# A change to a kernel

A Trainium2 kernel in raw Bass. Each change is traced through the code before it is run; then its result is given, and at the end why.

## The inputs

From the reference program:

~~~python
kernel_name = 'mk_macaron_d1_jaxref_r4_16e6c2'
_drawn_inputs = setup_inputs
def setup_inputs(seed: int=0):
    np.random.seed(seed)
    _w = jnp.asarray
    def _L0_attn_setup():
        import jax, jax.numpy as jnp
        import numpy as np
        B, T, C = (4, 1024, 256)
        H = 16
        LS = 64
        EPS = 1e-06
        def rmsnorm(x, w):
            xf = x.astype(jnp.float32)
            y = xf * jax.lax.rsqrt(jnp.mean(xf * xf, axis=-1, keepdims=True) + EPS)
            return y.astype(x.dtype) * w
        key = jax.random.key(seed)
        k1, k2, k3 = jax.random.split(key, 3)
        x = jax.random.normal(k1, (B, T, C), dtype=jnp.float32)
        w_qkv = jax.random.normal(k2, (C, 3 * C), dtype=jnp.float32) * (1.0 / np.sqrt(C))
        ln_w = jnp.ones((C,), dtype=jnp.float32)
        w_proj = jax.random.normal(k3, (C, C), dtype=jnp.float32) * (1.0 / np.sqrt(C))
        return {'x': x, 'w_qkv': w_qkv, 'ln_w': ln_w, 'w_proj': w_proj}
    _L0_attn_in = _L0_attn_setup()
    def _L0_ffn_setup():
        import jax, jax.numpy as jnp
        import numpy as np
        B, S, H = (4, 512, 256)
        E, K = (8, 2)
        I_R, I_S = (4 * H, 8 * H)
        CAP_FACTOR = 1.25
        SCALE = 1.0
        key = jax.random.key(seed)
        ks = jax.random.split(key, 9)
        std = 0.02
        return {'x': jax.random.normal(ks[0], (B, S, H), jnp.float32), 'router_w': std * jax.random.normal(ks[1], (E, H), jnp.float32), 'rg': std * jax.random.normal(ks[2], (E, H, I_R), jnp.float32), 'ru': std * jax.random.normal(ks[3], (E, H, I_R), jnp.float32), 'rd': std * jax.random.normal(ks[4], (E, I_R, H), jnp.float32), 'sg': std * jax.random.normal(ks[5], (H, I_S), jnp.float32), 'su': std * jax.random.normal(ks[6], (H, I_S), jnp.float32), 'sd': std * jax.random.normal(ks[7], (I_S, H), jnp.float32)}
    _L0_ffn_in = _L0_ffn_setup()
    _d = {'L0_attn_x': _L0_attn_in['x'], 'L0_attn_w_qkv': _L0_attn_in['w_qkv'], 'L0_attn_ln_w': _L0_attn_in['ln_w'], 'L0_attn_w_proj': _L0_attn_in['w_proj'], 'L0_ffn_router_w': _L0_ffn_in['router_w'], 'L0_ffn_rg': _L0_ffn_in['rg'], 'L0_ffn_ru': _L0_ffn_in['ru'], 'L0_ffn_rd': _L0_ffn_in['rd'], 'L0_ffn_sg': _L0_ffn_in['sg'], 'L0_ffn_su': _L0_ffn_in['su'], 'L0_ffn_sd': _L0_ffn_in['sd']}
    _x0 = _d['L0_attn_x']
    _d['L0_attn_x'] = jax.random.normal(jax.random.fold_in(jax.random.key(seed), 1), (2, 2048, 256), dtype=_x0.dtype)
    del _x0
    return _d
def setup_inputs(seed=0):
    import zlib
    import numpy as np
    out = dict(_drawn_inputs(seed))
    spreads = {'L0_attn_ln_w': (1.0, 0.2)}
    factors = {'L0_ffn_router_w': 3.758, 'L0_ffn_rg': 3.293, 'L0_ffn_ru': 3.254, 'L0_ffn_rd': 3.248}
    for name, (base, spread) in spreads.items():
        noise = np.random.default_rng([zlib.crc32(name.encode()), seed]).standard_normal(out[name].shape)
        drawn = base * np.exp(spread * noise) if base else spread * noise
        out[name] = jnp.asarray(drawn.astype(out[name].dtype))
    for name, factor in factors.items():
        out[name] = (out[name] * factor).astype(out[name].dtype)
    return out
~~~

## The kernel

This version passes the check below. Parts that the changes do not touch are left out, as marked.

~~~python
import math
from contextlib import ExitStack
import concourse.bass as bass
from concourse import mybir
F32 = mybir.dt.float32
F32R = mybir.dt.float32r
I32 = mybir.dt.int32
ALU = mybir.AluOpType
ACT = mybir.ActivationFunctionType
AX = mybir.AxisListType.X
P = 128
LN_EPS = 1e-5
# ... lines 13 to 15 left out
GROUP = 64
HD = 16
def wait(eng, semaphore, value):
    if value > 0:
        eng.wait_ge(semaphore, value)
def program(nc, x_in, w_qkv, ln_w, w_proj, router_w, rg, ru, rd, sg, su, sd, out):
    B, S, C = x_in.shape
    T = B * S
    E = router_w.shape[0]
    I = rg.shape[2]
# ... lines 26 to 28 left out
    KC = C // P
# ... lines 30 to 33 left out
    SB = 512
# ... lines 35 to 38 left out
    NH = C // HD
    assert C == 256 and KC == 2 and I == 1024 and SU == 2 and NCH == 8 and EBLOCK == (384, 256) and NB == 8
    PIECE = 2 * KC * P + C
    HALF_PIECE = PIECE // 2
    ROW = C + 1 + E
    UNITS = SU + E
# ... lines 45 to 51 stand in the diff
    with ExitStack() as ctx:
        def dram(name, shape, dt):
            return nc.dram_tensor(name, shape, dt, kind="Internal").ap()
        def sb(name, shape, dt, on=ctx):
            return on.enter_context(nc.sbuf_tensor(name, shape, dt))
        def psum(name, shape):
# ... lines 58 to 62 left out
        heads_d = dram("heads_d", [2, 2, PAIRS, PARTS, HD, C], F32)
# ... lines 64 to 75 left out
        causal = sb("causal", [P, GROUP], F32)
# ... lines 77 to 120 left out
        zh = sb("zh", [P, 2, KC, SB], F32R)
        zl = sb("zl", [P, 2, KC, SB], F32R)
        sg_s = sb("sg_s", [P, 2, SB], F32)
        h_s = sb("h_s", [P, 2, SB], F32)
        hh = sb("hh", [P, 2, SB], F32R)
        hl = sb("hl", [P, 2, SB], F32R)
# ... lines 127 to 129 left out
        w0 = sb("w0", [P, 2, NCH, PIECE], F32R, ffn_mem)
        xr = sb("xr", [P, 2, MAXT, ROW], F32, ffn_mem)
        eo = sb("eo", [P, 2, MAXT, C], F32, ffn_mem)
        ffn_mem.close()
        att = ExitStack()
        aw = sb("aw", [P, 2, KC, 4 * C], F32R, att)
# ... lines 136 to 143 stand in the diff
        vv = sb("vv", [P, VDEEP, NH // 2, 2, 64], F32R, att)
        azn = sb("azn", [P, C], F32, att)
        azh = sb("azh", [P, KC, P], F32R, att)
        azl = sb("azl", [P, KC, P], F32R, att)
        qk = sb("qk", [P, 2, C], F32, att)
        p_s = sb("p_s", [P, NH, GROUP], F32, att)
        smax = sb("smax", [P, NH], F32, att)
        ph = sb("ph", [P, NH // 2, P], F32R, att)
        pl = sb("pl", [P, NH // 2, P], F32R, att)
        den_a = sb("den_a", [P, NH], F32, att)
        rden = sb("rden", [P, NH], F32, att)
        y_s = sb("y_s", [P, C], F32, att)
        yh = sb("yh", [P, KC, P], F32R, att)
        yl = sb("yl", [P, KC, P], F32R, att)
        ssq = sb("ssq", [P, 2], F32, att)
        spare = sb("spare", [P, 1], F32, att)
        qke = sb("qke", [P, 2], F32, att)
        qkr = sb("qkr", [P, 2], F32, att)
        ast = sb("ast", [P, 6], F32, att)
        amv = sb("amv", [P, 2, 2], F32, att)
        ave = sb("ave", [P, 2], F32, att)
        ard = sb("ard", [P, 2], F32, att)
        att.close()
# ... lines 167 to 171 left out
        up_p = [gate_up_p[:, 1, :], quad[:, 1, :]]
        names = """const x_l0 x_l1 gate_full silu_done up_full h_done hh_done down_done hl_done hl_fused h_last hh_last hl_last down_last added_last
            warm x_first ln_first ln_late first_rows first_t first_zh
            eo_done shared_added misc_full misc_free st_in0 st_in1 first_in0 first_in1 first_in2 first_in3 wh_done wh_half wl_done
            ln_st ln_a ln_b ln_c ln_v ln_r ln_m ln_var ln_rstd ln_z zh_done zsv0 zsv1 zin0 zin1 r_in rt rt_in rt_mask rt_gap rt_exp
            rt_slot rt_rows scat0 scat1 xr_in0 xr_in1 meta_done
# ... lines 178 to 184 stand in the diff
        FIRST_COUNT = [48, 48, 80, 80]
        FIRST_GROUP = [0, 1, 2, 2, 3, 3, 3, 3]
        FIRST_AT = {0: 2, 1: 4, 2: 6}
        first_bank = lambda h: misc[:, h, :].rearrange("p (k c) -> p k c", k=KC)
        first_half = lambda h: slice(h * SB // 2, (h + 1) * SB // 2)
        x_l = [sm["x_l0"], sm["x_l1"]]
        zsv = [sm["zsv0"], sm["zsv1"]]
        zin = [sm["zin0"], sm["zin1"]]
        st_in = [sm["st_in0"], sm["st_in1"]]
        scat = [sm["scat0"], sm["scat1"]]
        xr_in = [sm["xr_in0"], sm["xr_in1"]]
        sadd = [sm["sadd0"], sm["sadd1"]]
        y_sv = [sm["y_sv0"], sm["y_sv1"]]
        xs_in = [sm["xs_in0"], sm["xs_in1"]]
# ... lines 199 to 206 stand in the diff
            return FB * f + PH[phase] + b
        def chunk(f, phase, b, c):
            return NCH * blk(f, phase, b) + c
        BEHIND = 2
        LAST = chunk(1, "s1", NB - 1, NCH - 1)
        last_half = lambda h: slice(h * SB // 2, (h + 1) * SB // 2)
        def block_steps(k):
            return {"stats": (k - 2, 3), "var0": (k - 2, 4), "var1": (k - 2, 5), "rows": (k - 1, 1), "T": (k - 1, 2), "R": (k - 1, 3),
# ... lines 215 to 218 left out
        STEPS_OF[0][1] = {"stats": (0, 2), "var0": (0, 2), "var1": (0, 3), "rows": (0, 4), "T": (0, 5), "R": (0, 6), "route0": (0, 6),
                          "route1": (0, 7), "route2": (1, 0), "M": (1, 1), "route3": (1, 1), "route4": (1, 2)}
        STEPS_OF[0][2].update(stats=(0, 5), var0=(0, 6), var1=(0, 7))
# ... lines 222 to 266 left out
        LAG = {"stats": 4, "z": 5, "keys": 6, "probs": 7, "out": 8}
# ... lines 268 to 292 left out
        def _(pe):
# ... lines 294 to 300 left out
            def gate(n, z, c, buf, ncol):
                w = W[buf]
                wait(pe, sm["silu_done"], bank_before(n) + 1)
# ... lines 304 to 306 left out
            def up(n, z, c, buf, ncol):
                w = W[buf]
                wait(pe, sm["h_done"], bank_before(n) + 1)
# ... lines 310 to 313 left out
            def out_free(f, phase, b):
                if phase == "e" and b > 1:
                    pe.wait_ge(sm["eo_done"], NEB * f + b - 1)
                elif phase == "e" and b == 1:
                    pe.wait_ge(sm["misc_free"], use[(f, "M", NB - 1)] + 1)
                elif phase == "s1" and b == 0:
                    pe.wait_ge(sm["eo_done"], NEB * f + NEB - 1)
                else:
                    prev = before(phase, b)
                    wait(pe, sm["shared_added"], shared_count(f, *prev) if prev else 2 * NB * f)
# ... lines 324 to 341 left out
            def prep_transposes(f, b):
                m = use[(f, "T", "s0", b)]
                pe.wait_ge(sm["ln_z"], NB * f + b + 1)
                wait(pe, sm["misc_free"], m)
# ... lines 346 to 349 left out
            def row_transposes(f, b, k):
                par = b % 2
                pe.wait_ge(xr_in[par], 16 * (XB * f + b // 2 + 1))
                pe.wait_ge(sm["misc_free"], use[(f, "T", "e", b, k)])
# ... lines 354 to 356 left out
            def router_product(f, b):
                pe.wait_ge(sm["misc_free"], use[(f, "R", "s0", b)])
# ... lines 359 to 367 left out
            def route_product(f, k):
# ... lines 369 to 371 left out
                pe.wait_ge(sm["misc_free"], use[(f, "M", k)])
# ... lines 373 to 375 left out
            def ready(f, phase, b):
                if phase == "s0":
                    pe.wait_ge(sm["misc_free"], use[(f, "T", "s0", b)] + 1)
                elif phase == "e":
                    pe.wait_ge(sm["misc_free"], use[(f, "T", "e", b, KC - 1)] + 1)
# ... lines 381 to 402 left out
            def blocks(f, phase, todo):
                for b in todo:
                    ncol = EBLOCK[b % 2] if phase == "e" else SB
# ... lines 406 to 425 left out
            def z_transpose(t, uses):
                pe.wait_ge(sm["a_zn"], t + 1)
                wait(pe, sm["a_pl"], t - 2)
                if uses:
                    pe.wait_ge(sm["misc_free"], max(uses) + 1)
# ... lines 431 to 435 left out
                for k in range(KC):
                    last = pe.transpose(quad[:, 1, k * P:(k + 1) * P], y_s[:, k * P:(k + 1) * P], ident[:, :])
                last.then_inc(sm["a_yt"], 1)
            def project(t):
                pe.wait_ge(sm["a_yl"], t + 1)
# ... lines 441 to 463 stand in the diff
                        last = pe.transpose(misc[:, 0, o:o + P], qk[:, j, k * P:(k + 1) * P], ident[:, :])
# ... lines 465 to 471 stand in the diff
                    pe.wait_ge(sm["misc_free"], max(uses) + 1)
                for j in range(NH // 2):
                    last = pe.transpose(misc[:, j // 4, (j % 4) * P:(j % 4 + 1) * P],
# ... lines 475 to 486 stand in the diff
                    o = (j % 4) * P
                    for g, rows in ((1, P), (0, GROUP + 2)):
                        own = slice(GROUP * g, GROUP * g + GROUP)
                        at = (4 * (2 * (j // 4) + g) + j % 4) * P - GROUP * g
                        last = pe.matmul(quad[0:rows, j // 4, o:o + P].rearrange("p (r c) -> p r c", r=2),
# ... lines 492 to 503 stand in the diff
                    o = (j % 4) * P
                    pe.matmul(quad[:, j // 4, o:o + P], ph[:, j, :], vv[:, q, j, :, :].rearrange("p a c -> p (a c)"), start=True, stop=False)
                    last = pe.matmul(quad[:, j // 4, o:o + 64], pl[:, j, :], vv[:, q, j, 0, :], start=False, stop=True)
                last.then_inc(sm["a_y"], 1)
            def uses_by(f, b, c):
                return [u for (uf, *key), u in use.items() if uf == f and key[0] in "TRM" and key[1] != "e"
                        and STEPS_OF[f][key[-1]][key[0]] < (b, c)]
            def fused_step(s):
                f, phase, b, c = fused_chunk(s)
                z, keys, probs, out, ahead = (tile_at(s, stage) for stage in ("z", "keys", "probs", "out", "stats"))
# ... lines 514 to 516 left out
                uses = uses_by(pf, pb, c)
# ... lines 518 to 521 left out
                gate(n, b % 2, c, buf, SB)
# ... lines 523 to 526 left out
                if probs is not None:
                    prob_transposes(probs, z, uses)
                if out is not None:
                    project(out)
                if z is not None:
                    qkv(z, out)
                up(n, b % 2, c, buf, SB)
                if not early_down:
                    down_of(*chunk_before(f, phase, b, c))
# ... lines 536 to 542 stand in the diff
                    up(n + 1, b % 2, c + 1, buf, SB)
                if any(block_at(pf, step, pb, c) is not None for step in ("T", "R", "M")):
                    wait(pe, sm["a_pl"], probs + 1 if probs is not None else upto(s, -LAG["probs"]))
                    wait(pe, sm["a_qkl"], upto(s, 1 - LAG["z"]))
                    prep(pf, pb, c)
# ... lines 548 to 554 stand in the diff
                assert all(block_at(pf, step, pb, c + 1) is None for step in ("T", "R", "M"))
                if ahead is not None:
                    z_transpose(ahead, uses_by(pf, pb, c + 1))
            def fused():
# ... lines 559 to 565 stand in the diff
            def idle_products(n):
                for _ in range(n):
                    pe.matmul(out_p[:, 1, :], ones[:, :], hh[:, 1, :], start=True, stop=True)
            def first_transposes():
                for j in range(BT):
                    pe.wait_ge(*((sm["first_rows"], j + 1) if j < BT - 1 else (sm["ln_z"], 1)))
                    for k in range(KC):
                        o = k * SB // 2 + j % 2 * P
# ... lines 574 to 582 left out
            pe.wait_ge(sm["pool_const"], POOL_CONSTS)
# ... lines 584 to 601 left out
        def _(act):
            def prep_high(f, b):
                act.wait_ge(sm["misc_full"], use[(f, "T", "s0", b)] + 1)
                wait(act, sm["up_full"], NCH * (blk(f, "s0", b) - 1))
                wait(act, zsv[b % 2], 32 * (NB // 2 * f + b // 2))
# ... lines 607 to 615 left out
            def piece_high(f, u, j):
# ... lines 617 to 620 left out
                elif u == 0:
# ... lines 622 to 631 left out
            def silu(n, ncol):
                act.wait_ge(sm["gate_full"], n + 1)
                wait(act, sm["h_done"], n - 1)
                nc.scalar.activation(sg_s[:, n % 2, 0:ncol], gate_p[bank_of(n)][:, 0:ncol], ACT.Silu).then_inc(sm["silu_done"], 1)
            def h_high(n, ncol):
                if n == LAST:
                    act.wait_ge(sm["down_done"], n - 1)
                    for h in range(2):
                        act.wait_ge(sm["h_last"], h + 1)
                        nc.scalar.copy(hh[:, n % 2, last_half(h)], h_s[:, n % 2, last_half(h)]).then_inc(sm["hh_last"], 1)
                    return
                act.wait_ge(sm["h_done"], n + 1)
                wait(act, sm["down_done"], n - 1)
                nc.scalar.copy(hh[:, n % 2, 0:ncol], h_s[:, n % 2, 0:ncol]).then_inc(sm["hh_done"], 1)
# ... lines 646 to 653 left out
            def blocks(f, phase, todo):
                for b in todo:
                    ncol = EBLOCK[b % 2] if phase == "e" else SB
                    for c in range(NCH):
# ... lines 658 to 664 left out
                        h_high(n, ncol)
# ... lines 666 to 669 left out
                        elif phase == "e":
# ... lines 671 to 680 left out
            def values_high(t):
                act.wait_ge(sm["a_v"], t + 1)
                wait(act, sm["a_y"], t + 1 - VDEEP)
                for g in range(2):
                    for r in range(2):
                        src = quad[64 * g:64 * g + 64, 1, 0:C].rearrange("p (j r d) -> p j r d", r=2, d=HD)[:, :, r, :]
                        o = 32 * g + HD * r
                        last = nc.scalar.copy(vv[64 * r:64 * r + 64, t % VDEEP, :, 0, o:o + HD], src)
                last.then_inc(sm["a_vh"], 1)
            def fused_step(s):
                f, phase, b, c = fused_chunk(s)
                z, keys, probs, out, ahead = (tile_at(s, stage) for stage in ("z", "keys", "probs", "out", "stats"))
# ... lines 693 to 695 left out
                if out is not None:
                    act.wait_ge(sm["a_yt"], out + 1)
                    wait(act, sm["a_x"], out)
                    nc.scalar.copy(yh[:, :, :], chunks(quad[:, 1, 0:C])).then_inc(sm["a_yh"], 1)
                silu(n, SB)
                if probs is not None:
                    act.wait_ge(sm["a_pt"], probs + 1)
                    wait(act, sm["a_y"], probs)
                    nc.scalar.copy(ph[:, :, :], pairs).then_inc(sm["a_ph"], 1)
                if z is not None:
                    act.wait_ge(sm["a_qk"], z + 1)
                    wait(act, sm["a_qke"], z)
                    wait(act, sm["a_qkt"], z)
                    for j in range(2):
                        nc.scalar.activation(qk[:, j, :], quad[:, 0, j * C:(j + 1) * C], ACT.Square,
                                             accum_out=ssq[:, j:j + 1]).then_inc(sm["a_sq"], 1)
                    values_high(z)
                h_high(n, SB)
                silu(n + 1, SB)
                if z is not None:
                    heads_high(z)
# ... lines 717 to 731 stand in the diff
            def fused():
                for s in range(FSTEPS):
                    if s == 2:
# ... lines 735 to 741 stand in the diff
            act.wait_ge(sm["r_in"], 16 * KC)
            nc.scalar.copy(router[:, :, 0, :], router_s[:, :, :]).then_inc(sm["rt_in"], 1)
            for h, done in ((0, "first_zh"), (1, "zh_done")):
                act.wait_ge(sm["misc_full" if h else "first_t"], 1)
                nc.scalar.copy(zh[:, 0, :, first_half(h)], first_bank(h)).then_inc(sm[done], 1)
            first_high(1)
# ... lines 748 to 754 left out
        def _(dve):
# ... lines 756 to 790 left out
            def ln_rows(f, b):
                dve.wait_ge(sm["ln_rstd"], NB * f + b + 1)
                wait(dve, scat[b % 2], BT * TOPK * 16 * (NB // 2 * f + b // 2))
# ... lines 794 to 798 left out
            def prep_low(f, b):
                dve.wait_ge(sm["zh_done"], (NB + KC * NEB) * f + b + 1)
                v.tensor_tensor(zl[:, b % 2, :, :], misc[:, :, :], zh[:, b % 2, :, :], ALU.subtract).then_inc(sm["misc_free"], 1)
            def row_low(f, b, k):
                dve.wait_ge(sm["zh_done"], (NB + KC * NEB) * f + NB + KC * b + k + 1)
                ncol = EBLOCK[b % 2]
                v.tensor_tensor(zl[:, b % 2, k, 0:ncol], misc[:, 0, 0:ncol], zh[:, b % 2, k, 0:ncol],
                                ALU.subtract).then_inc(sm["misc_free"], 1)
            def meta(f, b):
                par, q, n = b % 2, b % 4, ETILES[b % 2]
                dve.wait_ge(xr_in[par], 16 * (XB * f + b // 2 + 1))
                wait(dve, sadd[par], SADD[par] * (XB * f + b // 2 - 1))
# ... lines 811 to 813 left out
            def logits(f, b):
                dve.wait_ge(sm["misc_full"], use[(f, "R", "s0", b)] + 1)
                both = misc[:, 0, 0:2 * BT * E].rearrange("p (t a e) -> p t e a", a=2, e=E)
                v.tensor_reduce(lg[:, :, :], both, AX, ALU.add).then_inc(sm["misc_free"], 1)
# ... lines 818 to 824 left out
            def expert_row(f, b, j):
# ... lines 826 to 828 left out
                wait(dve, sadd[par], SADD[par] * (XB * f + b // 2))
# ... lines 830 to 862 left out
            def first_best(values, best, chosen):
                then(v.tensor_reduce(best[:, :], values[:, :, :], AX, ALU.max))
                then(TT(pick[:, :, :], values[:, :, :], over_experts(best), ALU.is_equal))
# ... lines 866 to 868 left out
            def route0(f, k):
                dve.wait_ge(sm["misc_free"], use[(f, "R", "s0", k)] + 1)
# ... lines 871 to 887 left out
            def route3(f, k):
                dve.wait_ge(sm["misc_full"], use[(f, "M", k)] + 1)
                at = misc[:, 0, 0:BT * E].rearrange("p (e t) -> p t e", t=BT)
                then(TS(over[:, :, :], at, float(CAP), FAR, ALU.is_ge, ALU.mult))
                TT(pos[:, :, :], over[:, :, :], at, ALU.add).then_inc(sm["misc_free"], 1)
            def route_slots(f, k):
                dve.wait_ge(sm["misc_free"], use[(f, "M", k)] + 1)
# ... lines 895 to 911 left out
            def h_product(n, ncol):
                dve.wait_ge(sm["silu_done"], n + 1)
                dve.wait_ge(sm["up_full"], n + 1)
                if in_fused(n - 2):
                    wait_hl(dve, n - 2)
                v.tensor_tensor(h_s[:, n % 2, 0:ncol], up_p[bank_of(n)][:, 0:ncol], sg_s[:, n % 2, 0:ncol], ALU.mult).then_inc(sm["h_done"], 1)
# ... lines 918 to 936 left out
            def prep_others(f, b, c):
                for step, run in (("route0", route0), ("route1", route1), ("route2", route2), ("route3", route_slots), ("route4", route4),
                                  ("rows", ln_rows), ("stats", ln_stats), ("var0", ln_var0), ("var1", ln_var1)):
# ... lines 940 to 949 left out
            def blocks(f, phase, todo):
                for b in todo:
                    ncol = EBLOCK[b % 2] if phase == "e" else SB
                    prev = before(phase, b)
                    for c in range(NCH):
# ... lines 955 to 961 left out
                        h_product(n, ncol)
# ... lines 963 to 970 left out
                        if phase == "s0":
# ... lines 972 to 976 left out
                            elif n == 1:
                                route1(0, 0)
                                first_low(4)
                            elif n <= 4:
                                first_low(n + 3)
                            prep(f, b, c)
                        elif phase == "e":
# ... lines 984 to 989 left out
                        elif b == 0 and 1 <= c <= ETILES[1]:
                            expert_row(f, NEB - 1, c - 1)
            def fused_low(n):
                dve.wait_ge(sm["hh_done"], n + 1)
                v.tensor_tensor(hl[:, n % 2, :], h_s[:, n % 2, :], hh[:, n % 2, :], ALU.subtract).then_inc(sm["hl_fused"], 1)
            chunks = lambda ap: ap.rearrange("p (k c) -> p k c", k=KC)
            pairs = misc[:, :, :].rearrange("p b (j c) -> p (b j) c", c=P)
            def stats(t):
                m = t % 2
                dve.wait_ge(sm["shared_added"], shared_count(0, "s1", t // BT))
                v.bn_stats(ast[:, :], xtile(t)).then_inc(sm["av"], 1)
                dve.wait_ge(sm["av"], 3 * t + 1)
                v.bn_aggr(amv[:, m, :], ast[:, :]).then_inc(sm["av"], 1)
                dve.wait_ge(sm["av"], 3 * t + 2)
                v.tensor_scalar(ave[:, m:m + 1], amv[:, m, 1:2], LN_EPS, None, ALU.add).then_inc(sm["av"], 1)
            def normal(t):
                m = t % 2
                dve.wait_ge(sm["a_rs"], t + 1)
                wait(dve, sm["a_t"], t)
                v.tensor_scalar(azn[:, :], xtile(t), amv[:, m, 0:1], ard[:, m:m + 1], ALU.subtract, ALU.mult).then_inc(sm["a_zn"], 1)
            def values_low(t):
                dve.wait_ge(sm["a_vh"], t + 1)
                q = t % VDEEP
                for g in range(2):
                    for r in range(2):
                        src = quad[64 * g:64 * g + 64, 1, 0:C].rearrange("p (j r d) -> p j r d", r=2, d=HD)[:, :, r, :]
                        o = 32 * g + HD * r
                        rows = slice(64 * r, 64 * r + 64)
                        last = v.tensor_tensor(vv[rows, q, :, 1, o:o + HD], src, vv[rows, q, :, 0, o:o + HD], ALU.subtract)
                last.then_inc(sm["a_vl"], 1)
            def qk_normal(t):
                dve.wait_ge(sm["a_qr"], t + 1)
                wait(dve, sm["a_qkt"], t)
                for j in range(2):
                    last = v.scalar_tensor_tensor(out=qk[:, j, :], in0=quad[:, 0, j * C:(j + 1) * C], scalar=qkr[:, j:j + 1],
                                                  in1=lnw[:, :], op0=ALU.mult, op1=ALU.mult)
                last.then_inc(sm["a_qn"], 1)
# ... lines 1027 to 1033 stand in the diff
                dve.wait_ge(sm["a_s"], t + 1)
                wait(dve, sm["a_pt"], t)
                v.tensor_tensor(p_s[:, :, :], quad[:, :, :].rearrange("p b (h c) -> p (b h) c", c=GROUP),
                                causal[:, :].unsqueeze(1).broadcast_to([P, NH, GROUP]), ALU.add).then_inc(sm["a_masked"], 1)
            def highest(t):
                dve.wait_ge(sm["a_masked"], t + 1)
                wait(dve, sm["a_sub"], t)
                v.tensor_reduce(smax[:, :], p_s[:, :, :], AX, ALU.max).then_inc(sm["a_max"], 1)
            def outputs(t):
                dve.wait_ge(sm["a_y"], t + 1)
                wait(dve, sm["a_yt"], t)
                yp = quad[:, :, :].rearrange("p b (j a c) -> p (b j) c a", a=2, c=64)
                for g in range(2):
                    rows = slice(64 * g, 64 * g + 64)
                    last = v.tensor_reduce(y_s[rows, :].rearrange("p (j c) -> p j c", c=2 * HD), yp[rows, :, 32 * g:32 * g + 32, :], AX, ALU.add)
                last.then_inc(sm["a_ysum"], 1)
                dve.wait_ge(sm["a_rden"], t + 1)
                dve.wait_ge(sm["a_ysum"], t + 1)
                y_heads = y_s[:, :].rearrange("p (h d) -> p h d", d=HD)
                v.tensor_tensor(y_heads, y_heads, rden[:, :].unsqueeze(2).broadcast_to([P, NH, HD]), ALU.mult).then_inc(sm["a_yn"], 1)
            def inverse_sums(t):
                dve.wait_ge(sm["a_den"], t + 1)
                wait(dve, sm["a_yn"], t)
                v.reciprocal(rden[:, :], den_a[:, :]).then_inc(sm["a_rden"], 1)
            def row_sums(t):
                dve.wait_ge(sm["a_exp"], t + 1)
                wait(dve, sm["a_yn"], t)
                v.tensor_reduce(den_a[:, :], p_s[:, :, :], AX, ALU.add).then_inc(sm["a_den"], 1)
# ... lines 1062 to 1068 left out
            def fused_step(s):
                f, phase, b, c = fused_chunk(s)
                z, keys, probs, out, ahead = (tile_at(s, stage) for stage in ("z", "keys", "probs", "out", "stats"))
# ... lines 1072 to 1075 left out
                if ahead is not None and c:
                    stats(ahead)
# ... lines 1078 to 1082 left out
                    for j in range(ETILES[1]):
                        expert_row(0, NEB - 1, j)
                elif c == 0:
                    add_shared(0 if prev[0] == "s1" else 1, *prev)
                if ahead is not None and c:
                    normal(ahead)
                if out is not None:
                    dve.wait_ge(sm["a_x"], out + 1)
# ... lines 1091 to 1102 stand in the diff
                if z is not None:
# ... lines 1104 to 1112 stand in the diff
                if z is not None:
# ... lines 1114 to 1128 stand in the diff
                        dve.wait_ge(sm["aw_h"], 1)
                        v.tensor_tensor(aw[:, 1, :, :], aw_s[:, :, :], aw[:, 0, :, :], ALU.subtract).then_inc(sm["aw_l"], 1)
                    if s == LAG["stats"]:
                        dve.wait_ge(sm["a_const"], 1)
                    fused_step(s)
                others(FSTEPS - 1, 0)
# ... lines 1135 to 1179 left out
            last.then_inc(sm["misc_free"], 1)
            dve.wait_ge(sm["pool_const"], POOL_CONSTS)
# ... lines 1182 to 1197 left out
        def _(pool):
            g = nc.gpsimd
            k = [0]
            def then(ins):
                k[0] += 1
                ins.then_inc(sm["pool_const"], 1)
                pool.wait_ge(sm["pool_const"], k[0])
# ... lines 1205 to 1212 left out
            for row in range(0, P, GROUP):
                own = causal[row:row + GROUP, :]
                then(g.affine_select(out=own, in_=own, compare_op=ALU.is_ge, fill=-3.0e38, base=0,
                                     pattern=[[-1, GROUP]], channel_multiplier=1))
# ... lines 1217 to 1220 left out
                                   (prio[:, :, :], tile_expert(NT), dict(pattern=[[0, BT], [-1, E]], base=E, channel_multiplier=0)),
                                   (base[:, :, :], tile_expert(2 * NT), dict(pattern=[[0, BT], [CAP, E]], base=0, channel_multiplier=0))):
                then(g.iota(src, **args))
                then(g.tensor_copy(dst, src))
            assert k[0] == POOL_CONSTS, k[0]
            def attention_pads():
# ... lines 1227 to 1236 stand in the diff
                g.memset(vv[:, :, :, :, :].bitcast(F32), 0.0).then_inc(sm["a_const"], 1)
                pool.wait_ge(sm["a_const"], 1)
            def root(t):
                m = t % 2
                pool.wait_ge(sm["av"], 3 * t + 3)
                g.tensor_tensor(ard[:, m:m + 1], ave[:, m:m + 1], mhalf[:, 0:1], ALU.pow).then_inc(sm["a_rs"], 1)
            def piece_low(j):
                pool.wait_ge(sm["wh_done"], piece_of(1, 0, j) + 1)
                w = W[buf_of(1, 0)]
                g.tensor_tensor(w[:, 1, j, :], stage[:, j % 2, :], w[:, 0, j, :], ALU.subtract).then_inc(sm["wl_done"], 1)
            def fused_step(s):
# ... lines 1248 to 1259 stand in the diff
                                    smax[:, :].unsqueeze(2).broadcast_to([P, NH, GROUP]), ALU.subtract).then_inc(sm["a_sub"], 1)
                refill = c - 2 if phase == "s1" and b == NB - 1 else c + NCH - 2 if phase == "s0" and b == 0 else -1
                if 0 <= refill < NCH:
                    piece_low(refill)
                    piece_low(refill + 1)
            def ln(f, k):
# ... lines 1266 to 1294 left out
            def expert_sums(f):
                for b in range(NEB):
                    par, q = b % 2, b % 4
                    wait(pool, sadd[1 - par], SADD[1 - par] * (XB * f + (b + 1) // 2))
# ... lines 1299 to 1309 left out
            def first_low(j):
                pool.wait_ge(sm["wh_done"], j + 1)
                wait(pool, sm["wl_done"], j)
# ... lines 1313 to 1337 left out
        def _(sp):
            def load_piece(f, u, j):
# ... lines 1340 to 1342 left out
                if 1 <= u <= E:
                    e = u - 1
                    rows = lambda w: w[e].rearrange("(k p) i -> p k i", p=P)[:, :, j * P:(j + 1) * P]
                    gate, up, down = rows(rg), rows(ru), rd[e, j * P:(j + 1) * P, :]
                else:
                    i0 = (0 if u == 0 else NCH) + j
                    rows = lambda w: w.rearrange("(k p) i -> p k i", p=P)[:, :, i0 * P:(i0 + 1) * P]
                    gate, up, down = rows(sg), rows(su), sd[i0 * P:(i0 + 1) * P, :]
# ... lines 1351 to 1354 left out
            def save_z(f, b):
                sp.wait_ge(sm["misc_free"], use[(f, "T", "s0", b)] + 1)
                cols = slice(b * SB, (b + 1) * SB)
                sp.dma_start(zh_d[:, :, cols], zh[:, b % 2, :, :].bitcast(F32)).then_inc(zsv[b % 2], 16)
                sp.dma_start(zl_d[:, :, cols], zl[:, b % 2, :, :].bitcast(F32)).then_inc(zsv[b % 2], 16)
            def load_z(f, phase, b):
                sp.wait_ge(sm["up_full"], NCH * (blk(f, phase, b) - 1))
                sp.wait_ge(zsv[b % 2], 32 * (NB // 2 * f + b // 2 + 1))
                cols = slice(b * SB, (b + 1) * SB)
                sp.dma_start(zh[:, b % 2, :, :].bitcast(F32), zh_d[:, :, cols]).then_inc(zin[b % 2], 16)
                sp.dma_start(zl[:, b % 2, :, :].bitcast(F32), zl_d[:, :, cols]).then_inc(zin[b % 2], 16)
            def load_rows(f, b):
                par, n = b % 2, ETILES[b % 2]
                if b >= 2:
                    sp.wait_ge(sm["misc_free"], use[(f, "T", "e", b - 2, KC - 1)] + 1)
# ... lines 1370 to 1378 left out
            def load_x(b):
                wait(sp, x_l[b % 2], 16 * (b // 2))
                sp.dma_start(x[:, BT * b:BT * b + BT, :], x_rows[:, BT * b:BT * b + BT, :]).then_inc(x_l[b % 2], 16)
            def load_sums(f, b):
                wait(sp, xs_in[b % 2], 16 * (NB // 2 * f + b // 2))
                sp.dma_start(x[:, BT * b:BT * b + BT, :], y_rows[f][:, BT * b:BT * b + BT, :]).then_inc(xs_in[b % 2], 16)
            INIT_TILES = E * CAP // P // NB
            def init_slots(f, i):
                sp.dma_start(slots_d[f].rearrange("(t p) c -> p t c", p=P)[:, i * INIT_TILES:(i + 1) * INIT_TILES, :],
                             empty[:, :].unsqueeze(1).broadcast_to([P, INIT_TILES, ROW])).then_inc(sm["init"], 16)
# ... lines 1389 to 1397 stand in the diff
                                     src[:, j, :].bitcast(F32)).then_inc(landed[par], 16)
# ... lines 1399 to 1414 stand in the diff
                sp.dma_start(aw_s[:, :, 0:3 * C], w_qkv.rearrange("(k p) d -> p k d", p=P)).then_inc(sm["aw_in"], 16)
                sp.dma_start(aw_s[:, :, 3 * C:4 * C], w_proj.rearrange("(k p) d -> p k d", p=P)).then_inc(sm["aw_in"], 16)
                sp.dma_start(lnw[:, :], ln_w.rearrange("(a c) -> a c", a=1).broadcast_to([P, C])).then_inc(sm["aw_in"], 16)
                for par in range(2):
                    sp.wait_ge(sadd[par], SADD[par] * XB)
                for b in range(NB):
                    load_sums(0, b)
                for s in range(FSTEPS):
# ... lines 1423 to 1425 left out
                    if phase == "s1" and b == NB - 1:
# ... lines 1427 to 1431 left out
                        elif c > 2:
# ... lines 1433 to 1440 left out
                    if phase == "s0" and b == 1:
                        if c == 2:
                            save_base(1, 0)
                        if c == 4:
                            save_z(1, 2)
# ... lines 1446 to 1452 stand in the diff
                    if f and b < BEHIND:
                        continue
                    for (pb, c), j in PIECE_AT[f].items():
                        if pb == b and (f or j >= 2):
                            load_piece(f, 1, j)
# ... lines 1458 to 1494 left out
            def first_piece(j):
                st_ = raw[:, j, :]
                rows = lambda w: w.rearrange("(k p) i -> p k i", p=P)[:, :, j * P:(j + 1) * P]
                sp.dma_start(st_[:, 0:KC * P].rearrange("p (k i) -> p k i", k=KC), rows(sg)).then_inc(first_in[j], 16)
                sp.dma_start(st_[:, KC * P:2 * KC * P].rearrange("p (k i) -> p k i", k=KC), rows(su)).then_inc(first_in[j], 16)
# ... lines 1500 to 1519 left out
            sp.wait_ge(sm["pool_const"], POOL_CONSTS)
# ... lines 1521 to 1556 left out
~~~

## The check

Each version is built for the chip and then run in the instruction-level simulator with its race detector on. The run must end, and the outputs must be finite and agree with the reference within bounds. A version can fail by a data race, a semaphore race, a deadlock, NaN or inf, wrong values, a read of memory that it has not written, or a refusal by the build. The simulator fills memory that was never written with NaN and refuses most reads of bytes that still belong to an earlier tile.

## Change 1, to the kernel above

~~~diff
--- before.py
+++ after.py
@@ -45,7 +45,8 @@
     FB = SU * NB + NEB
     VDEEP = 3
     PAIRS = C // HD // 2
-    PARTS = 4
+    PARTS = 3
+    HROWS = PARTS * HD
     MAXSLOT = E * CAP - 1
     x_rows = x_in.rearrange("b s c -> (b s) c").rearrange("(t p) c -> p t c", p=P)
     out_rows = out.rearrange("b s c -> (b s) c").rearrange("(t p) c -> p t c", p=P)
@@ -136,8 +137,8 @@
         raw_att = ExitStack()
         aw_s = sb("aw_s", [P, KC, 4 * C], F32, raw_att)
         raw_att.close()
-        k_t = sb("k_t", [P, NH // 2, 2, P], F32R, att)
-        q_t = sb("q_t", [P, NH, 2, GROUP], F32R, att)
+        k_t = sb("k_t", [2 * HROWS, NH // 2, 2, P], F32R, att)
+        q_t = sb("q_t", [2 * HROWS, NH, 2, GROUP], F32R, att)
         qkh = sb("qkh", [P, 2, C], F32R, att)
         qkl = sb("qkl", [P, 2, C], F32R, att)
         lnw = sb("lnw", [P, C], F32, att)
@@ -178,7 +179,7 @@
             sadd0 sadd1 y_sv0 y_sv1 xs_in0 xs_in1 o_sv0 o_sv1 init
             aw_in aw_h aw_l av a_zn a_rs a_qke a_qr a_sub a_t a_zh a_zl a_qk a_v a_sq a_qn a_s
             a_exp a_pt a_ph a_pl a_vh a_vl a_y a_yn a_yt a_yh a_yl a_o a_x a_pad a_const a_qkt a_qkh a_qkl
-            qkh_sv0 qkh_sv1 qkl_sv0 qkl_sv1 q_in0 q_in1 k_in0 k_in1 a_masked a_ysum a_max a_rden a_den pool_const""".split()
+            qkh_sv0 qkh_sv1 qkl_sv0 qkl_sv1 heads_in0 heads_in1 a_masked a_ysum a_max a_rden a_den pool_const""".split()
         sm = {n: sem(n) for n in names}
         W = [w0, w1]
         first_in = [sm["first_in0"], sm["first_in1"], sm["first_in2"], sm["first_in3"]]
@@ -199,8 +200,7 @@
         o_sv = [sm["o_sv0"], sm["o_sv1"]]
         qkh_sv = [sm["qkh_sv0"], sm["qkh_sv1"]]
         qkl_sv = [sm["qkl_sv0"], sm["qkl_sv1"]]
-        q_in = [sm["q_in0"], sm["q_in1"]]
-        k_in = [sm["k_in0"], sm["k_in1"]]
+        heads_in = [sm["heads_in0"], sm["heads_in1"]]
         PH = {"s0": 0, "e": NB, "s1": NB + NEB}
         LEN = {"s0": NB, "e": NEB, "s1": NB}
         def blk(f, phase, b):
@@ -441,23 +441,20 @@
                 split_product(quad[:, 1, C:2 * C], [(yh[:, k, :], yl[:, k, :], aw[:, 0, k, 3 * C:4 * C], aw[:, 1, k, 3 * C:4 * C])
                                                     for k in range(KC)], KC).then_inc(sm["a_x"], 1)
             def qkv(t, out):
-                pe.wait_ge(sm["a_zl"], t + 1)
-                wait(pe, sm["a_vl"], t)
-                wait(pe, sm["a_qn"], t)
-                wait(pe, sm["a_masked"], t - 1)
-                if out is not None:
-                    pe.wait_ge(sm["a_ysum"], out + 1)
+                if out is None:
+                    pe.wait_ge(sm["a_zl"], t + 1)
+                    wait(pe, sm["a_masked"], t - 1)
                 for dst, c0, c1, done in ((quad[:, 0, :], 0, 2 * C, "a_qk"), (quad[:, 1, 0:C], 2 * C, 3 * C, "a_v")):
                     if c0 and out is not None:
                         pe.wait_ge(sm["a_o"], out + 1)
                     split_product(dst, [(azh[:, k, :], azl[:, k, :], aw[:, 0, k, c0:c1], aw[:, 1, k, c0:c1])
                                         for k in range(KC)], KC).then_inc(sm[done], 1)
-            def head_transposes(t, uses):
+            def head_transposes(t):
                 pe.wait_ge(sm["a_qn"], t + 1)
-                wait(pe, sm["a_pl"], t - 1)
-                wait(pe, sm["a_qkl"], t)
-                if uses:
-                    pe.wait_ge(sm["misc_free"], max(uses) + 1)
+                if t >= 2:
+                    pe.wait_ge(sm["a_pl"], t - 1)
+                else:
+                    wait(pe, sm["a_qkl"], t)
                 for j in range(2):
                     for k in range(KC):
                         o = j * C + k * P
@@ -465,7 +462,6 @@
                 last.then_inc(sm["a_qkt"], 1)
             def prob_transposes(t, z, uses):
                 pe.wait_ge(sm["a_exp"], t + 1)
-                wait(pe, sm["a_pl"], t)
                 pe.wait_ge(sm["a_qkl"], z if z is not None else NT)
                 pe.wait_ge(sm["a_zl"], z + 1 if z is not None else NT)
                 if uses:
@@ -475,12 +471,10 @@
                                         p_s[:, 2 * j:2 * j + 2, :].rearrange("p h d -> p (h d)"), ident[:, :])
                 last.then_inc(sm["a_pt"], 1)
             def scores(t, z, out):
-                pe.wait_ge(q_in[t % 2], 16 * (t // 2 + 1))
-                pe.wait_ge(k_in[t % 2], 32 * (t // 2 + 1))
+                pe.wait_ge(heads_in[t % 2], 48 * (t // 2 + 1))
                 if z is not None:
-                    pe.wait_ge(sm["a_qn"], z + 1)
                     pe.wait_ge(sm["a_vl"], z + 1)
-                if out is not None:
+                elif out is not None:
                     pe.wait_ge(sm["a_o"], out + 1)
                 queries = q_t[:, :, :, :].rearrange("p i a c -> p (i a c)")
                 for j in range(NH // 2):
@@ -492,12 +486,12 @@
                                          queries[:, at:at + rows],
                                          k_t[:, j, :, own], start=(g == 1), stop=True, skip_group_check=(g == 0))
                 last.then_inc(sm["a_s"], 1)
-            def values(t, keys, out):
-                pe.wait_ge(sm["a_pl"], t + 1)
-                pe.wait_ge(sm["a_vl"], t + 1)
+            def values(t, z, keys, out):
+                if z is None:
+                    pe.wait_ge(sm["a_pl"], t + 1)
                 if keys is not None:
                     pe.wait_ge(sm["a_masked"], keys + 1)
-                if out is not None:
+                elif out is not None:
                     pe.wait_ge(sm["a_o"], out + 1)
                 q = t % VDEEP
                 for j in range(NH // 2):
@@ -536,7 +530,7 @@
                 loaded(f, phase, b, c + 1)
                 gate(n + 1, b % 2, c + 1, buf, SB)
                 if z is not None:
-                    head_transposes(z, uses)
+                    head_transposes(z)
                 if keys is not None:
                     scores(keys, z, out)
                 if c == 0:
@@ -548,7 +542,7 @@
                 if c:
                     up(n + 1, b % 2, c + 1, buf, SB)
                 if probs is not None:
-                    values(probs, keys, out)
+                    values(probs, z, keys, out)
                 if c == 0:
                     out_free(f, phase, b)
                 down_of(f, phase, b, c)
@@ -559,7 +553,7 @@
                 for s in range(FSTEPS):
                     if s == LAG["stats"]:
                         pe.wait_ge(sm["aw_l"], 1)
-                        pe.wait_ge(sm["a_pad"], 3)
+                        pe.wait_ge(sm["a_pad"], 2)
                         pe.wait_ge(sm["eo_done"], NEB)
                     fused_step(s)
                 pe.wait_ge(sm["a_o"], NT)
@@ -717,15 +711,16 @@
                 prep(pf, pb, c)
                 if 0 <= refill < NCH:
                     piece_high(1, 0, refill)
-                h_high(n + 1, SB)
                 if keys is not None:
                     nc.scalar.activation(spare[:, :], mhalf[:, 0:1], ACT.Exp)
-                    act.wait_ge(sm["a_sub"], keys + 1)
-                    nc.scalar.activation(p_s[:, :, :], p_s[:, :, :], ACT.Exp, scale=float(HD) ** -0.5).then_inc(sm["a_exp"], 1)
+                h_high(n + 1, SB)
                 if ahead is not None:
                     act.wait_ge(sm["a_t"], ahead + 1)
                     wait(act, sm["a_v"], ahead)
                     nc.scalar.copy(azh[:, :, :], chunks(misc[:, 1, 0:C])).then_inc(sm["a_zh"], 1)
+                if keys is not None:
+                    act.wait_ge(sm["a_sub"], keys + 1)
+                    nc.scalar.activation(p_s[:, :, :], p_s[:, :, :], ACT.Exp, scale=float(HD) ** -0.5).then_inc(sm["a_exp"], 1)
                 prep(pf, pb, c + 1)
                 if 0 <= refill < NCH:
                     piece_high(1, 0, refill + 1)
@@ -735,7 +730,7 @@
                         act.wait_ge(sm["aw_in"], 48)
                         nc.scalar.copy(aw[:, 0, :, :], aw_s[:, :, :]).then_inc(sm["aw_h"], 1)
                     if s == LAG["stats"]:
-                        act.wait_ge(sm["a_pad"], 3)
+                        act.wait_ge(sm["a_pad"], 2)
                         act.wait_ge(sm["a_const"], 1)
                     fused_step(s)
             first_high(0)
@@ -1027,7 +1022,7 @@
             def heads_low(t):
                 dve.wait_ge(sm["a_qkh"], t + 1)
                 if t:
-                    dve.wait_ge(qkl_sv[(t - 1) % 2], 64 * ((t - 1) // 2 + 1))
+                    dve.wait_ge(qkl_sv[(t - 1) % 2], 32 * ((t - 1) // 2 + 1))
                 v.tensor_tensor(qkl[:, :, :], misc[:, 0, :].rearrange("p (j c) -> p j c", j=2), qkh[:, :, :],
                                 ALU.subtract).then_inc(sm["a_qkl"], 1)
             def masked(t):
@@ -1091,12 +1086,7 @@
                     v.tensor_tensor(xtile(out), quad[:, 1, C:2 * C], xtile(out), ALU.add).then_inc(sm["a_o"], 1)
                 if probs is not None:
                     row_sums(probs)
-                if ahead is not None and c == 0:
-                    stats(ahead)
-                if probs is not None:
                     inverse_sums(probs)
-                if ahead is not None and c == 0:
-                    normal(ahead)
                 if probs is not None:
                     dve.wait_ge(sm["a_ph"], probs + 1)
                     v.tensor_tensor(pl[:, :, :], pairs, ph[:, :, :], ALU.subtract).then_inc(sm["a_pl"], 1)
@@ -1104,9 +1094,13 @@
                     dve.wait_ge(sm["a_sq"], 2 * z + 2)
                     wait(dve, sm["a_qr"], z)
                     v.tensor_scalar(qke[:, :], ssq[:, :], 1.0 / C, RMS_EPS, ALU.mult, ALU.add).then_inc(sm["a_qke"], 1)
-                h_product(n, SB)
+                if c:
+                    h_product(n, SB)
                 if z is not None:
                     qk_normal(z)
+                if not c:
+                    h_product(n, SB)
+                if z is not None:
                     values_low(z)
                 others(s - 1, 1)
                 fused_low(n)
@@ -1114,15 +1108,20 @@
                     heads_low(z)
                 if keys is not None:
                     masked(keys)
+                if ahead is not None and not c:
+                    stats(ahead)
+                if keys is not None:
                     highest(keys)
                 h_product(n + 1, SB)
+                if ahead is not None and not c:
+                    normal(ahead)
                 banks(s)
                 if probs is not None:
                     outputs(probs)
-                fused_low(n + 1)
                 if ahead is not None:
                     dve.wait_ge(sm["a_zh"], ahead + 1)
                     v.tensor_tensor(azl[:, :, :], chunks(misc[:, 1, 0:C]), azh[:, :, :], ALU.subtract).then_inc(sm["a_zl"], 1)
+                fused_low(n + 1)
             def fused():
                 for s in range(FSTEPS):
                     if s == 2:
@@ -1227,10 +1226,8 @@
                 pool.wait_ge(sm["aw_l"], 1)
                 g.memset(q_t[:, :, 1, :].bitcast(F32), 0.0).then_inc(sm["a_pad"], 1)
                 pool.wait_ge(sm["a_pad"], 1)
-                g.memset(k_t[0:64, :, 1, :].bitcast(F32), 0.0).then_inc(sm["a_pad"], 1)
+                g.memset(k_t[:, :, :, :].bitcast(F32), 0.0).then_inc(sm["a_pad"], 1)
                 pool.wait_ge(sm["a_pad"], 2)
-                g.memset(k_t[64:128, :, 0, :].bitcast(F32), 0.0).then_inc(sm["a_pad"], 1)
-                pool.wait_ge(sm["a_pad"], 3)
             def attention_consts():
                 for par in range(2):
                     pool.wait_ge(sadd[par], SADD[par] * XB)
@@ -1248,12 +1245,14 @@
                 f, phase, b, c = fused_chunk(s)
                 z, keys, ahead = (tile_at(s, stage) for stage in ("z", "keys", "stats"))
                 n = chunk(f, phase, b, c)
-                if ahead is not None:
+                if ahead is not None and c:
                     root(ahead)
                 if z is not None:
                     pool.wait_ge(sm["a_qke"], z + 1)
                     g.tensor_tensor(qkr[:, :], qke[:, :], mhalf[:, 0:2], ALU.pow).then_inc(sm["a_qr"], 1)
                 prep_fused(s)
+                if ahead is not None and not c:
+                    root(ahead)
                 if keys is not None:
                     pool.wait_ge(sm["a_max"], keys + 1)
                     g.tensor_tensor(p_s[:, :, :], p_s[:, :, :],
@@ -1389,9 +1388,7 @@
             def save_heads(t, src, done, landed, parts):
                 par = t % 2
                 sp.wait_ge(done, t + 1)
-                if t >= 2:
-                    sp.wait_ge(q_in[par], 16 * (t // 2))
-                    sp.wait_ge(k_in[par], 32 * (t // 2))
+                wait(sp, heads_in[par], 48 * (t // 2))
                 for j in range(2):
                     for part in parts[j]:
                         sp.dma_start(heads_d[par, j, :, part, :, :],
@@ -1399,16 +1396,16 @@
             def load_heads(t):
                 par = t % 2
                 sp.wait_ge(qkh_sv[par], 64 * (t // 2 + 1))
-                sp.wait_ge(qkl_sv[par], 64 * (t // 2 + 1))
-                sp.wait_ge(sm["a_pad"], 3)
+                sp.wait_ge(qkl_sv[par], 32 * (t // 2 + 1))
+                sp.wait_ge(sm["a_pad"], 2)
                 wait(sp, sm["a_s"], t)
                 rows = heads_d[par].rearrange("q h a d t -> q (h a d) t")
                 sp.dma_start(q_t[:, :, 0, :].rearrange("p (x m) t -> p x m t", x=2 * KC).bitcast(F32),
-                             rows[0].rearrange("(m p) (x t) -> p x m t", p=P, t=GROUP)).then_inc(q_in[par], 16)
+                             rows[0].rearrange("(m p) (x t) -> p x m t", p=2 * HROWS, t=GROUP)).then_inc(heads_in[par], 16)
                 for r in range(2):
-                    mine = rows[1].rearrange("(m r p) (c t) -> r p c m t", r=2, p=GROUP, c=KC)[r]
-                    sp.dma_start(k_t[GROUP * r:GROUP * r + GROUP, :, r, :].rearrange("p (c m) t -> p c m t", c=KC).bitcast(F32),
-                                 mine).then_inc(k_in[par], 16)
+                    mine = rows[1].rearrange("(m r p) (c t) -> r p c m t", r=2, p=HROWS, c=KC)[r]
+                    sp.dma_start(k_t[HROWS * r:HROWS * r + HROWS, :, r, :].rearrange("p (c m) t -> p c m t", c=KC).bitcast(F32),
+                                 mine).then_inc(heads_in[par], 16)
             def fused():
                 load_z(0, "s1", 1)
                 sp.wait_ge(sm["down_done"], NCH * blk(0, "s1", 0))
@@ -1446,7 +1443,7 @@
                     z = tile_at(s, "z")
                     if z is not None:
                         save_heads(z, qkh, sm["a_qkh"], qkh_sv, ((0, 2), (0, 1)))
-                        save_heads(z, qkl, sm["a_qkl"], qkl_sv, ((1, 3), (2, 3)))
+                        save_heads(z, qkl, sm["a_qkl"], qkl_sv, ((1,), (2,)))
                         load_heads(z)
             def shared_phase_0(f):
                 for b in range(NB):
~~~

### Trace

1. The diff in order.
- `PARTS` 4 to 3, `HROWS` = 48: the DRAM scratch `heads_d`.
- `k_t`, `q_t`: 128 to 96 partitions.
- `q_in*`, `k_in*` merge into `heads_in*`.
- PE `qkv`, `head_transposes`, `prob_transposes`, `scores`, `values`: waits dropped or made conditional (quad, misc, vv).
- `a_pad` target 3 to 2 on PE, ACT and SP; two memsets instead of three.
- ACT: exp moves behind the `azh` copy, and `h_high(n + 1)` behind the Exp on `spare`.
- DVE: `qkl_sv` target 64 to 32; for c == 0 `stats` and `normal` move late and `h_product(n)` goes behind `qk_normal`; `azl` goes before `fused_low(n + 1)`.
- Pool: for c == 0 `root` goes behind `prep_fused`.
- SP: saves and loads for three parts.

2. Shapes. `PAIRS` = 256/16/2 = 8, so `rows[0]` has 8*3*16 = 384 rows of 256. "(m p)" with p = 96 gives m = 4; t = 64 gives x = 4; the destination "(x m)" is 16 = NH. For keys, "(m r p)" with r = 2, p = 48 gives m = 4, and c = 2 leaves t = 128; the destination "(c m)" is 8. One m holds two heads of 48 rows, and r = 0, 1 land at partitions 0 to 47 and 48 to 95. Partition 48 is started only by a DMA. Matmuls and memsets start at partition 0, and the contraction is 96 rows for both operands.

3. Which products remain? Queries hold high in parts 0 and 2, low in 1; keys hold high in 0 and 1, low in 2. The products are high*high, low*high, high*low. Only low*low goes, a second-order residual after both splits. All three parts of both sides are written: (0,2)+(1) and (0,1)+(2). No unwritten DRAM row is loaded.

4. Padding. `k_t[:, :, :, :]` is zeroed whole, then each r writes only its block, leaving `[0:48, :, 1]` and `[48:96, :, 0]` zero. `q_t[:, :, 1, :]` is zeroed and `[:, :, 0, :]` is loaded. `load_heads` waits `a_pad` 2, the count of the last memset, so the new overlap of the key memset and key load is ordered. `queries[:, at:at+rows]`: j=0, g=1 starts at 448, a zero block, then data; column indexing is unchanged.

5. DMA counts. qkh saves are 4 DMAs = 64; qkl 2 DMAs = 32; loads 3 = 48. t=0: waits 64, 32, then scores waits 48. t=2: save waits `heads_in[0]` 48, the whole of load 0. t=31: 48*16 = 768. Can two loads of one parity share the count in flight, the case the DMA page of the Trainium skill warns of? Load t waits `a_s` >= t; scores(t-2) lies before that and waited for all of load t-2. No. `heads_low(t)` waits 32*((t-1)//2+1), the complete count of save t-1, before `qkl` is overwritten.

6. `qkv` with out present (s >= 8). It writes quad bank 0 and `[1, 0:C]`. The former waits named azl(z), values_low(z-1), qk_normal(z-1), masked(z-2), ysum(out). `project(out)` just before waits `a_yl` out+1, a DVE increment of step s. DVE ran the rest in step s-1, and the Trainium skill's TensorE page calls the DVE queue strict FIFO. ACT readers are covered: qke waits `a_sq`, values_low waits `a_vh`. The `a_o` wait before the bank 1 product stays. With out absent (s = 5, 6, 7), `a_zl` z+1 comes at the end of DVE step s-1, behind values_low(z-1), and no outputs precede. Ordered.

7. `head_transposes` writes misc bank 0. For t >= 2, `a_pl` t-1 is pl(t-2), in DVE step s, behind heads_low(t-1); that one waited for the ACT read. For t = 0, 1 the `a_qkl` wait stays. Who covers `uses` there, since prob_transposes does not run at s = 5, 6? At s = 5, 6 `pb` is -7, before any T, R or M of f = 1, so `uses` is empty and the dropped `misc_free` wait was not issued there. From t = 2, prob_transposes waits the same `uses`. Closed.

8. `prob_transposes(t)` lost `a_pl` t. With z present, `a_zl` z+1 is at the end of DVE step s-1, after pl(t-1). At s=37 (z absent, probs 30), `a_qkl` 32 from step 36 follows pl(29). At s=38 (probs 31), values(30) in step 37 waited `a_pl` 31 because z is None. Every tail trip is covered.

9. `scores` with z: `a_vl` z+1 follows qk_normal(z) and the out add on DVE. Without z it waits `a_o` if out exists. `values` with z: head_transposes(z) waited `a_pl` z-1 = t+1, and values_low(t) is two steps older. With keys, `a_masked` keys+1 follows the out add; at s=38, 39 keys is None and `a_o` is waited. Bank 1 is never written under the DVE add.

10. ACT order. azh waits z_transpose(ahead), which needs values, masked, down_of(n) and `a_zn`; none needs exp(keys), whose readers, prob_transposes and row_sums, are in step s+1. h_high(n+1) needs h_product(n+1), which does not need exp either. No cycle.

11. DVE order. azl now precedes fused_low(n+1). azl needs a_zh, then z_transpose and down_of(n), which uses hl(n), already made; down(n+1) is issued in the next step. For c == 0 `h_product(n)` follows qk_normal, which needs a_qr from qke and `a_qkt` z of the previous step, while PE's up(n) precedes head_transposes. up(n+1) waits for h_product(n), still ahead. No loop.

12. Late stats for c == 0 (s = 4, 8, ...). stats sits behind add_shared; highest follows it; Pool does qkr, prep_fused, root, sub; then normal, then PE z_transpose. root needs only stats. Could prep_fused(s) wait for something behind normal, such as `banks(s)`? Its body is left out. On the printed lines the DVE others run before, and a later-step dependence would already have hung the old code through sub, exp and azl. Only banks(s) or outputs would be newly exposed; nothing printed shows Pool waiting for either at c == 0.

13. Weighing. The widest new freedom is `qkv` overwriting quad with no wait of its own; `project`'s `a_yl` wait closes it. Scratch counts, layouts and pad zeros agree. The remaining risk is the unseen `prep_fused` order at c == 0. The forecast is that the version passes.

Verdict before the run: it passes the check (chance of passing: 82 in 100).

### Result

The version passed the check. It also gave the right result on a Trainium2 chip.

## Why change 1 passed

A near version failed with a data race:

~~~text
RaceCondition: Single-core race (core 0)
READ(p_s) without proper synchronization with prior op WRITE(p_s) which is Pool instruction #158, but this READ is only synchronized with Pool instructions through #157.
Prior Instruction I-28784 :  PL TensorTensor wait:S[a_max]>=3 out=[dt.float32@p_s_set:[[1024, 128], [1, 1024]]] in=[dt.float32@p_s_set:[[1024, 128], [1, 1024]], dt.float32@smax_set:[[16, 128], [1, 16], [0, 64]]] op=AluOpType.subtract  update:S[a_sub]++1
Current Instruction I-23927 : DVE TensorReduce wait:S[a_yn]>=1 out=[dt.float32@den_a_set:[[16, 128], [1, 16]]] in=[dt.float32@p_s_set:[[1024, 128], [64, 16], [1, 64]]] op=AluOpType.add axis=AxisListType.X  update:S[a_den]++1
~~~

From that version to this one:

~~~diff
--- before.py
+++ after.py
@@ -1085,10 +1085,7 @@
                     dve.wait_ge(sm["a_x"], out + 1)
                     v.tensor_tensor(xtile(out), quad[:, 1, C:2 * C], xtile(out), ALU.add).then_inc(sm["a_o"], 1)
-                if probs is not None and c:
+                if probs is not None:
                     row_sums(probs)
                     inverse_sums(probs)
-                if ahead is not None and c == 0:
-                    stats(ahead)
-                    normal(ahead)
                 if probs is not None:
                     dve.wait_ge(sm["a_ph"], probs + 1)
@@ -1112,9 +1109,11 @@
                 if keys is not None:
                     masked(keys)
+                if ahead is not None and not c:
+                    stats(ahead)
+                if keys is not None:
                     highest(keys)
                 h_product(n + 1, SB)
-                if probs is not None and not c:
-                    row_sums(probs)
-                    inverse_sums(probs)
+                if ahead is not None and not c:
+                    normal(ahead)
                 banks(s)
                 if probs is not None:
@@ -1247,5 +1246,5 @@
                 z, keys, ahead = (tile_at(s, stage) for stage in ("z", "keys", "stats"))
                 n = chunk(f, phase, b, c)
-                if ahead is not None:
+                if ahead is not None and c:
                     root(ahead)
                 if z is not None:
@@ -1253,4 +1252,6 @@
                     g.tensor_tensor(qkr[:, :], qke[:, :], mhalf[:, 0:2], ALU.pow).then_inc(sm["a_qr"], 1)
                 prep_fused(s)
+                if ahead is not None and not c:
+                    root(ahead)
                 if keys is not None:
                     pool.wait_ge(sm["a_max"], keys + 1)
~~~

The place that could most easily break is `p_s`. It is one buffer that carries tile after tile: `masked(keys)` writes it, `highest(keys)` raises `a_max`, and Pool then subtracts in place. `row_sums(probs)` must read the previous tile's exponentials before that. Here `if probs is not None: row_sums(probs)` stands ahead of `masked(keys)` on DVE at every c, so Pool's `a_max` wait also puts the subtraction behind the read.

The near version, when c was 0, ran `row_sums(probs)` after `highest(keys)` and `h_product(n + 1, SB)`. The message fits tile numbers: the read waits `a_yn` >= 1, so t = 1; the write waits `a_max` >= 3, so keys = 2. That is step 8, where c is 0. The read's own `a_exp` wait of 2 covers only tile 1's exponential, so Pool's third subtraction is unordered with it. `masked(2)` had also already replaced tile 1's data, so the sums would be of the wrong contents (not run beyond the race).

The deciding rule comes from the code: where only a DVE increment releases a shared buffer's next writer, the last DVE read of the old tile must precede that increment in DVE order. The Trainium skill's TensorE page supports the DVE queue being strict FIFO; the message confirms the missing order.

The trace in hindsight. The forecast was right. No step decided the `p_s` order. Step 10 placed `row_sums` in step s+1 but did not test it against `masked(keys)` and Pool's subtraction. Steps 6 to 9 close the dropped waits on quad and misc.

False: step 9, "at s=38, 39 keys is None and `a_o` is waited": at s=39 probs would be 32, outside tiles 0 to 31, so `values` is not called; only s=38 takes that wait. Step 13, "with no wait of its own": `qkv` keeps `pe.wait_ge(sm["a_o"], out + 1)` before its second product; only bank 0 goes without. Also false: step 12, "Only banks(s) or outputs would be newly exposed": `fused_low(n + 1)` stands behind `normal(ahead)` too, and when c is 0 the old code reached it without waiting for anything behind `prep_fused(s)`, so it is newly exposed as well.

Step 6 rests on the unprinted increment of `a_yl`, step 12 on the unprinted `prep_fused`. The completed run settles the doubt about `prep_fused` when c is 0.

To carry over. When DVE work on a buffer shared by successive tiles is moved within a software-pipelined step, check that the old tile's last read still precedes the new tile's write and the increment that releases another engine's in-place write. A wait for the old tile's producer does not hold back the next writer.
